# A change to a kernel

A Trainium2 kernel in Tile. Each change is traced through the code before it is run; then its result is given, and at the end why.

## The inputs

From the reference program:

~~~python
kernel_name = 'mk_conv_seq_d2_conv_nchw512_ba0c9a'
def setup_inputs(seed: int = 0):
    np.random.seed(seed)
    _w = jnp.asarray
    def _rec_inputs():
        import jax
        import jax.numpy as jnp
        _gk = jax.random.key(seed)
        x = -0.0003929 + 0.9999 * jax.random.normal(jax.random.fold_in(_gk, 1), (8, 512, 64, 64), jnp.float32)
        return x
    x = _rec_inputs()
    def _L0_conv_setup():
        import jax, jax.numpy as jnp
        import numpy as np
        B, C, H, W = (8, 512, 64, 64)
        K = 8
        def conv1x1(x, w, b):
            return jnp.einsum('bchw,oc->bohw', x, w) + b[None, :, None, None]
        def maxpool2x2(x):
            b, c, h, w = x.shape
            return x.reshape(b, c, h // 2, 2, w // 2, 2).max(axis=(3, 5))
        key = jax.random.key(seed)
        ks = jax.random.split(key, 9)
        Cqk, Cv = (C // K, C // 2)
        sc = lambda fan_in: 1.0 / np.sqrt(fan_in)
        return {'x': jax.random.normal(ks[0], (B, C, H, W), jnp.float32), 'Wf': jax.random.normal(ks[1], (Cqk, C), jnp.float32) * sc(C), 'bf': jnp.zeros((Cqk,), jnp.float32), 'Wg': jax.random.normal(ks[2], (Cqk, C), jnp.float32) * sc(C), 'bg': jnp.zeros((Cqk,), jnp.float32), 'Wh': jax.random.normal(ks[3], (Cv, C), jnp.float32) * sc(C), 'bh': jnp.zeros((Cv,), jnp.float32), 'Wv': jax.random.normal(ks[4], (C, Cv), jnp.float32) * sc(Cv), 'bv': jnp.zeros((C,), jnp.float32), 'gamma': jnp.float32(0.5)}
    _L0_conv_all = _L0_conv_setup()
    _L0_conv_in = {k: v for k, v in _L0_conv_all.items() if k in ('Wf', 'bf', 'Wg', 'bg', 'Wh', 'bh', 'Wv', 'bv', 'gamma', )}
    del _L0_conv_all
    def _L1_conv_setup():
        import jax, jax.numpy as jnp
        import numpy as np
        PARAM = 10.0
        EPS = 1e-10
        def delu(x):
            return PARAM * jax.nn.relu(x) + jnp.exp(PARAM * jnp.minimum(x, 0.0))
        key = jax.random.key(seed)
        ks = jax.random.split(key, 8)
        B, C, H, W = (8, 512, 64, 64)
        d = C // 8
        x = jax.random.normal(ks[0], (B, C, H, W), dtype=jnp.float32)
        wq = jax.random.normal(ks[1], (d, C), dtype=jnp.float32) * 0.02
        bq = jnp.zeros((d,), dtype=jnp.float32)
        wk = jax.random.normal(ks[2], (d, C), dtype=jnp.float32) * 0.02
        bk = jnp.zeros((d,), dtype=jnp.float32)
        wv = jax.random.normal(ks[3], (C, C), dtype=jnp.float32) * 0.02
        bv = jnp.zeros((C,), dtype=jnp.float32)
        gamma = jnp.zeros((1,), dtype=jnp.float32) + 0.5
        return {'x': x, 'wq': wq, 'bq': bq, 'wk': wk, 'bk': bk, 'wv': wv, 'bv': bv, 'gamma': gamma}
    _L1_conv_all = _L1_conv_setup()
    _L1_conv_in = {k: v for k, v in _L1_conv_all.items() if k in ('wq', 'bq', 'wk', 'bk', 'wv', 'bv', 'gamma', )}
    del _L1_conv_all
    return {
        "x": x,
        "L0_conv_Wf": _L0_conv_in["Wf"],
        "L0_conv_bf": _L0_conv_in["bf"],
        "L0_conv_Wg": _L0_conv_in["Wg"],
        "L0_conv_bg": _L0_conv_in["bg"],
        "L0_conv_Wh": _L0_conv_in["Wh"],
        "L0_conv_bh": _L0_conv_in["bh"],
        "L0_conv_Wv": _L0_conv_in["Wv"],
        "L0_conv_bv": _L0_conv_in["bv"],
        "L0_conv_gamma": _L0_conv_in["gamma"],
        "L1_conv_wq": _L1_conv_in["wq"],
        "L1_conv_bq": _L1_conv_in["bq"],
        "L1_conv_wk": _L1_conv_in["wk"],
        "L1_conv_bk": _L1_conv_in["bk"],
        "L1_conv_wv": _L1_conv_in["wv"],
        "L1_conv_bv": _L1_conv_in["bv"],
        "L1_conv_gamma": _L1_conv_in["gamma"],
    }
~~~

## The kernel

This version passes the check below. Parts that the changes do not touch are left out, as marked.

~~~python
from contextlib import ExitStack
import concourse.bass as bass
import concourse.tile as tile
from concourse import mybir
from concourse._compat import with_exitstack
from concourse.masks import make_identity
F32 = mybir.dt.float32
U16 = mybir.dt.uint16
AF = mybir.ActivationFunctionType
ALU = mybir.AluOpType
AX = mybir.AxisListType
PARAM = 10.0
EPS = 1e-10
P = 128
QP = 32
CH = 512
SAFE = -1.0
@with_exitstack
def tile_two_attention_blocks(
    ctx: ExitStack,
    tc: tile.TileContext,
    x: bass.AP,
# ... lines 23 to 39 left out
):
    nc = tc.nc
    B, C, H, W = x.shape
    N = H * W
    D = WfT.shape[1]
    CV = WhT.shape[1]
    KT = C // P
    VT = CV // P
    NCHUNK = N // CH
    M = N // 4
    MT = M // P
    NT = CH // P
    TOTAL = B * NCHUNK
    HN = CH // 2
# ... lines 54 to 56 left out
    const = ctx.enter_context(tc.tile_pool(name="const", bufs=1))
    w_fg = const.tile([P, KT, 2 * D], F32, name="w_fg")
    nc.scalar.dma_start(out=w_fg[:, :, 0:D], in_=WfT.rearrange("(k p) o -> p k o", p=P))
    nc.scalar.dma_start(out=w_fg[:, :, D : 2 * D], in_=WgT.rearrange("(k p) o -> p k o", p=P))
    w_h = const.tile([P, KT, CV], F32, name="w_h")
    nc.scalar.dma_start(out=w_h, in_=WhT.rearrange("(k p) o -> p k o", p=P))
    b_fg = const.tile([P, 1], F32, name="b_fg")
    nc.scalar.dma_start(out=b_fg[0:D], in_=bf.rearrange("(p o) -> p o", o=1))
    nc.scalar.dma_start(out=b_fg[D : 2 * D], in_=bg.rearrange("(p o) -> p o", o=1))
    b_h = const.tile([P, VT], F32, name="b_h")
    nc.scalar.dma_start(out=b_h, in_=bh.rearrange("(k p) -> p k", p=P))
    w_v = const.tile([P, VT, C], F32, name="w_v")
    b_v0 = const.tile([P, KT], F32, name="b_v0")
    g0 = const.tile([P, 1], F32, name="g0")
    w_kqk = const.tile([P, KT, 3 * D], F32, name="w_kqk")
    b_kq = const.tile([P, 2], F32, name="b_kq")
    b_v1 = const.tile([P, C], F32, name="b_v1")
    g1 = const.tile([P, 1], F32, name="g1")
    ident = const.tile([P, P], F32, name="ident")
    make_identity(nc, ident)
    two = const.tile([P, D], F32, name="two")
    nc.gpsimd.tensor_tensor(two, ident[:, 0:D], ident[:, D : 2 * D], ALU.add)
    ones = const.tile([P, P], F32, name="ones")
    nc.gpsimd.memset(ones, 1.0)
    kk = const.tile([P, CH], F32, name="kk")
    kb = const.tile([P, P], F32, name="kb")
    nc.gpsimd.memset(kb, 0.0)
    gb_v0 = const.tile([P, KT], F32, name="gb_v0")
    b10_kq = const.tile([P, 2], F32, name="b10_kq")
    def winograd_weights(name, a11, a12, a21, a22, shape):
        t = const.tile([P, 4] + shape, F32, name=name)
        s1, s2, s3, s4 = (t[:, i] for i in range(4))
        def form():
            nc.vector.tensor_tensor(s1, a21, a22, ALU.add)
            nc.vector.tensor_tensor(s2, s1, a11, ALU.subtract)
            nc.vector.tensor_tensor(s3, a11, a21, ALU.subtract)
            nc.vector.tensor_tensor(s4, a12, s2, ALU.subtract)
        return {1: a11, 2: a12, 3: s4, 4: a22, 5: s1, 6: s2, 7: s3}, form
# ... lines 95 to 117 left out
    def prepare_late():
        nc.vector.tensor_scalar(gb_v0, b_v0, g0, None, ALU.mult)
        nc.vector.tensor_scalar(w_v, w_v, g0, None, ALU.mult)
        form_w_v7()
        nc.vector.tensor_scalar(b10_kq, b_kq, PARAM, None, ALU.mult)
        nc.vector.tensor_scalar(b_v1, b_v1, g1, None, ALU.mult)
    chk = const.tile([P, 2, TOTAL], F32, name="chk")
    def half(e):
        return slice(e * D, (e + 1) * D)
    def run(ctx, general):
        xa = ctx.enter_context(tc.tile_pool(name="xa", bufs=1))
        xb = ctx.enter_context(tc.tile_pool(name="xb", bufs=1))
        yc = ctx.enter_context(tc.tile_pool(name="yc", bufs=2))
        image = ctx.enter_context(tc.tile_pool(name="image", bufs=2))
        fpool = ctx.enter_context(tc.tile_pool(name="fpool", bufs=9))
        qpool = ctx.enter_context(tc.tile_pool(name="qpool", bufs=5))
        work1 = ctx.enter_context(tc.tile_pool(name="work1", bufs=1))
        work = ctx.enter_context(tc.tile_pool(name="work", bufs=2))
        temp = ctx.enter_context(tc.tile_pool(name="temp", bufs=7))
        turned = ctx.enter_context(tc.tile_pool(name="turned", bufs=1))
        small = ctx.enter_context(tc.tile_pool(name="small", bufs=4))
        rows = ctx.enter_context(tc.tile_pool(name="rows", bufs=2, space=bass.MemoryType.DRAM))
        psum = ctx.enter_context(tc.tile_pool(name="psum", bufs=8, space=bass.MemoryType.PSUM))
        def bank(name):
            return psum.tile([P, CH], F32, tag="m", name=name)
        def scratch(name):
            return temp.tile([P, CH], F32, tag="t", name=name)
        def blocks(name, tag):
            return work1.tile([P, 4, HN], F32, tag=tag, name=name)
        LEAD = NCHUNK + 1
        x_a, x_b = {}, {}
        def load_a(a):
            b, j = divmod(a, NCHUNK)
            if a == LEAD - 2:
                x_a[a] = xb.tile([P, KT, CH], F32, tag="xb", name=f"xa_{a}")
            elif a < LEAD - 2 and a % 3 < 2:
                if a == 0:
                    x_a["early"] = work1.tile([P, 2, KT, CH], F32, tag="E", name="x_early")
                x_a[a] = x_a["early"][:, a % 3]
            else:
                x_a[a] = xa.tile([P, KT, CH], F32, tag="xa", name=f"xa_{a}")
            if a == 0:
                for k in range(KT):
                    nc.sync.dma_start(out=x_a[a][:, k, :], in_=xr[b, :, k, bass.ts(j, CH)])
            else:
                if a == 1:
                    nc.gpsimd.tensor_copy(x_a[a][0:1, 0, 0:1], w_fg[0:1, 0, 2 * D - 1 : 2 * D])
                nc.sync.dma_start(out=x_a[a], in_=xr[b, :, :, bass.ts(j, CH)])
        def waits(s):
            return TOTAL - NCHUNK <= s < TOTAL - 1
        def load_b(s):
            b, j = divmod(s, NCHUNK)
            if waits(s - 1) and s % 2:
                x_b[s] = xa.tile([P, KT, CH], F32, tag="xa", name=f"xb_{s}")
            else:
                x_b[s] = xb.tile([P, KT, CH], F32, tag="xb", name=f"xb_{s}")
            nc.sync.dma_start(out=x_b[s], in_=xr[b, :, :, bass.ts(j, CH)])
        st = {}
        fgs, fs, vps = {}, {}, {}
        th, hs, es, sums, totals, rq, rtots, te, os_, to = ({} for _ in range(10))
        pxs, x_last, stored, late = [], {}, {}, {}
        kTs, xTs, pks, qq, halves, turned_halves = ({} for _ in range(6))
        def pool(dst, src):
            nc.vector.tensor_reduce(
                dst.rearrange("p (a b) -> p a b", b=W // 2),
                src.rearrange("p (a r b c) -> p a b r c", r=2, b=W // 2, c=2),
                AX.XY, ALU.max,
            )
        def image_of(a):
            b, j = divmod(a, NCHUNK)
            if j == 0 and b not in st:
                st[b] = {
                    "g": image.tile([P, MT // 2, P], F32, tag="g", name=f"g_{b}"),
                    "vT": image.tile([P, MT, CV], F32, tag="vT", name=f"vT_{b}"),
                    "ks": image.tile([P, NCHUNK], F32, tag="ks", name=f"ks_{b}"),
                    "G": image.tile([P, C], F32, tag="G", name=f"G_{b}"),
                }
            return st[b]
        def a_fg(a, at, t, t_f):
            j = a % NCHUNK
            def product():
                fg = fgs[a] = bank(f"fg_{a}")
                for k in range(KT):
                    nc.tensor.matmul(
                        fg, w_fg[:, k, :], x_a[a][:, k, :], start=(k == 0), stop=(k == KT - 1)
                    )
            def out_g():
                gp = work1.tile([P, P], F32, tag="gp", name=f"gp_{a}")
                pool(gp[D : 2 * D, :], fgs[a][D : 2 * D, :])
                nc.vector.tensor_scalar(
                    image_of(a)["g"][half(j % 2), j // 2, :], gp[D : 2 * D, :], b_fg[D : 2 * D],
                    None, ALU.add,
                )
            def out_f():
                fg = fgs[a]
                f = fs[a] = fpool.tile([P, CH], F32, tag="f", name=f"f_{a}")
                for e in range(2):
                    nc.scalar.activation(f[half(e)], fg[0:D], AF.Identity, bias=b_fg[0:D])
            at(t, product)
            at(t_f, out_f)
            at(t + 3.5, out_g)
        def a_h(a, at, t_sums, t, t_out_3, t_pool):
            hk = KT // 2
            def sums_of_x():
                b11, b12, b21, b22 = (
                    x_a[a][:, bass.ts(i, hk), bass.ts(j, HN)] for i in range(2) for j in range(2)
                )
                ta, tb = blocks(f"tha_{a}", "T2"), blocks(f"thb_{a}", "T3")
                t1, t2, t3, t4 = (u[:, bass.ts(i, hk), :] for u in (ta, tb) for i in range(2))
                nc.gpsimd.tensor_tensor(t1, b12, b11, ALU.subtract)
                nc.gpsimd.tensor_tensor(t2, b22, t1, ALU.subtract)
                nc.gpsimd.tensor_tensor(t3, b22, b12, ALU.subtract)
                nc.gpsimd.tensor_tensor(t4, t2, b21, ALU.subtract)
                th[a] = {1: b11, 2: b21, 3: b22, 4: t4, 5: t1, 6: t2, 7: t3}
            m = {}
            def product(i):
                m[i] = bank(f"H{i}_{a}")[:, 0:HN]
                for k in range(hk):
                    nc.tensor.matmul(
                        m[i], w_h7[i][:, k, :], th[a][i][:, k, :], start=(k == 0), stop=(k == hk - 1)
                    )
            def copy_1():
                u = m["m1"] = scratch(f"h1_{a}")
                nc.scalar.copy(u[:, 0:HN], m[1])
            def out_1():
                h = hs[a] = blocks(f"h_{a}", "T4").rearrange("p (v j) n -> p v (j n)", v=VT)
                nc.vector.tensor_tensor(h[:, 0, 0:HN], m["m1"][:, 0:HN], m[2], ALU.add)
            def out_2():
                h, u, w = hs[a], m["m1"], scratch(f"h2_{a}")
                u2, u3 = u[:, HN:CH], w[:, 0:HN]
                nc.vector.tensor_tensor(u2, u[:, 0:HN], m[6], ALU.add)
                nc.vector.tensor_tensor(h[:, 0, HN:CH], u2, m[5], ALU.add)
                nc.vector.tensor_tensor(h[:, 0, HN:CH], h[:, 0, HN:CH], m[3], ALU.add)
                m["u2"], m["u3"] = u2, u3
            def out_3():
                h, u2, u3 = hs[a], m["u2"], m["u3"]
                nc.vector.tensor_tensor(u3, u2, m[7], ALU.add)
                nc.vector.tensor_tensor(h[:, 1, HN:CH], u3, m[5], ALU.add)
                nc.vector.tensor_tensor(h[:, 1, 0:HN], u3, m[4], ALU.subtract)
            def out_pool():
                vp = vps[a] = work1.tile([P, VT, P], F32, tag="vp", name=f"vp_{a}")
                for v in range(VT):
                    pool(vp[:, v, :], hs[a][:, v, :])
            at(t_sums, sums_of_x)
            for i, n in ((1, 0), (2, 2), (3, 3), (6, 5), (5, 6), (7, 7), (4, 8)):
                at(t + 0.86 * n, product, i)
            at(t + 2.0, copy_1)
            at(t + 4.45, out_1)
            at(t + 6.1, out_2)
            at(t_out_3, out_3)
            at(t_pool, out_pool)
        def bias_v(a):
            for v in range(VT):
                vp = vps[a][:, v, :]
                nc.scalar.activation(vp, vp, AF.Identity, bias=b_h[:, v : v + 1])
        def split_v(a):
            w = work1.tile([P, 2, CH], U16, tag="w0", name=f"wv_{a}").rearrange("p h n -> p (h n)")
            w = halves["v", a] = w[:, 0 : 2 * CV]
            w = w.rearrange("p (h v n) -> p h v n", h=2, v=VT)
            nc.scalar.copy(w, vps[a].bitcast(U16).rearrange("p v (n h) -> p h v n", h=2))
        def turn_v(a):
            u = work1.tile([P, 2 * NT, P], U16, tag="u0", name=f"uv_{a}")[:, 0 : 2 * VT, :]
            turned_halves["v", a] = u
            nc.sync.dma_start_transpose(out=u, in_=halves["v", a])
        def join_v(a):
            b, j = divmod(a, NCHUNK)
            v = st[b]["vT"][:, j, :].bitcast(U16).rearrange("p (v c h) -> p h v c", v=VT, h=2)
            nc.scalar.copy(v, turned_halves["v", a].rearrange("p (h v) c -> p h v c", h=2))
        def a_turn(a):
            b, j = divmod(a, NCHUNK)
            vT = bank(f"pvT_{a}")
            for v in range(VT):
                nc.tensor.transpose(vT[:, bass.ts(v, P)], vps[a][:, v, :], ident)
            nc.scalar.copy(st[b]["vT"][:, j, :], vT[:, 0:CV])
        def sums_of_v(b):
# ... lines 293 to 296 left out
            s1, s2, s3, s4 = (
                work1.tile([P, hm, P], F32, tag=f"S{i}", name=f"S{i}_{b}") for i in range(1, 5)
# ... lines 299 to 304 left out
        def weigh(s, i):
            g = st[s // NCHUNK]["g"]
            sc = [bank(f"s_{s}_{i}_{e}") for e in range(2)]
            for e in range(2):
                nc.tensor.matmul(sc[e], g[half(e), i, :], fs[s][half(e), :], start=True, stop=True)
            if i == 0:
                es[s] = work1.tile([P, MT, CH], F32, tag="E", name=f"E_{s}")
            for e in range(2):
                nc.scalar.activation(es[s][:, 2 * i + e, :], sc[e], AF.Exp)
        def weigh_general(s, t):
            g = st[s // NCHUNK]["g"]
            sc = [bank(f"s_{s}_{t}_{e}") for e in range(2)]
            for e in range(2):
                nc.tensor.matmul(
                    sc[e], fs[s][half(e), bass.ts(t, P)], g[half(e), :, :], start=True, stop=True
                )
            nmaxs = []
            for e in range(2):
                nmaxs.append(small.tile([P, 1], F32, tag="nmax", name=f"nmax_{s}_{t}_{e}"))
                nc.vector.tensor_reduce(nmaxs[e], sc[e], AX.X, ALU.max, negate=True)
            nc.vector.tensor_tensor(nmaxs[0], nmaxs[0], nmaxs[1], ALU.min)
            if t == 0:
                es[s] = work1.tile([P, MT, CH], F32, tag="E", name=f"E_{s}")
            for e in range(2):
                p = scratch(f"p_{s}_{t}_{e}")
                nc.scalar.activation(p, sc[e], AF.Exp, bias=nmaxs[0])
                tr = bank(f"tr_{s}_{t}_{e}").rearrange("p (i n) -> p i n", n=P)
                for i in range(MT // 2):
                    nc.tensor.transpose(tr[:, i, :], p[:, bass.ts(i, P)], ident)
                for i in range(MT // 2):
                    nc.vector.tensor_copy(es[s][:, 2 * i + e, bass.ts(t, P)], tr[:, i, :])
        def weigh_two(s, i):
            (weigh_general if general else weigh)(s, i)
            (weigh_general if general else weigh)(s, i + 1)
        def sum_of_e(s, m):
            if m == 2:
                r = sums[s] = work1.tile([P, 2, CH], F32, tag="r", name=f"r_{s}")
                nc.vector.tensor_tensor(r, es[s][:, 0:2, :], es[s][:, 2:4, :], ALU.add)
            elif m < MT:
                nc.vector.tensor_tensor(sums[s], sums[s], es[s][:, m : m + 2, :], ALU.add)
            else:
                r = sums[s]
                nc.vector.tensor_tensor(r[:, 0, :], r[:, 0, :], r[:, 1, :], ALU.add)
        def by_quarters(s):
            return 1 < s < TOTAL - NCHUNK
        def total(s):
            if not by_quarters(s):
                totals[s] = bank(f"tot_{s}")
                nc.tensor.matmul(totals[s], ones, sums[s][:, 0, :], start=True, stop=True)
                return
            pt = totals[s] = bank(f"tot_{s}")[:, 0:P]
            for i in range(NT):
                nc.tensor.matmul(
                    pt[bass.ts(i, QP), :], ones[:, 0:QP], sums[s][:, 0, bass.ts(i, P)],
                    start=True, stop=True,
                )
        def invert(s):
            if by_quarters(s):
                rq[s] = work1.tile([P, P], F32, tag="rq", name=f"rq_{s}")
            else:
                rq[s] = rtots[s] = bank(f"rtot_{s}") if s else scratch(f"rtot_{s}")
            nc.vector.reciprocal(rq[s], totals[s])
        def spread_inverses(s):
            d = rows.tile([NT, P], F32, tag="rd", name=f"rd_{s}")
            nc.sync.dma_start(out=d, in_=rq[s][0:P:QP, :])
            u = rtots[s] = scratch(f"rb_{s}")
            nc.sync.dma_start(out=u, in_=d.rearrange("(o i) n -> o (i n)", o=1).to_broadcast([P, CH]))
        def keep_inverses(s):
            u, rtots[s] = rtots[s], bank(f"rtot_{s}")
            nc.scalar.copy(rtots[s], u)
        def look(s):
            pt = totals[s]
            nc.scalar.activation(pt, pt, AF.Copy, accum_out=chk[:, 0, s : s + 1])
            nc.scalar.activation(pt, rq[s], AF.Copy, accum_out=chk[:, 1, s : s + 1])
        def block(s, i, j):
            return es[s][:, bass.ts(i, MT // 2), bass.ts(j, HN)]
        def normalize_block(s, i, j):
            b = block(s, i, j)
            r = rtots[s][:, bass.ts(j, HN)].unsqueeze(1).to_broadcast([P, MT // 2, HN])
            nc.vector.tensor_tensor(b, b, r, ALU.mult)
        def sums_of_e(s, i):
            if i == 1:
                te[s] = {1: block(s, 0, 0), 2: block(s, 1, 0), 3: block(s, 1, 1)}
                te[s][5] = blocks(f"T1_{s}", "T1")
                nc.vector.tensor_tensor(te[s][5], block(s, 0, 1), block(s, 0, 0), ALU.subtract)
            elif i == 2:
                te[s][6] = blocks(f"T2_{s}", "T2")
                nc.vector.tensor_tensor(te[s][6], block(s, 1, 1), te[s][5], ALU.subtract)
            elif i == 3:
                te[s][7] = blocks(f"T3_{s}", "T3")
                nc.vector.tensor_tensor(te[s][7], block(s, 1, 1), block(s, 0, 1), ALU.subtract)
            else:
                te[s][4] = blocks(f"T4_{s}", "T4")
                nc.vector.tensor_tensor(te[s][4], te[s][6], block(s, 1, 0), ALU.subtract)
        def attend(s, at, ts):
            v7, hm, m = st[s // NCHUNK]["v7"], MT // 2, {}
            def product(i):
                m[i] = bank(f"M{i}_{s}")[:, 0:HN]
                for k in range(hm):
                    nc.tensor.matmul(
                        m[i], v7[i][:, k, :], te[s][i][:, k, :], start=(k == 0), stop=(k == hm - 1)
                    )
                if i == 1:
                    m["m1"] = scratch(f"m1_{s}")
                    nc.scalar.copy(m["m1"][:, 0:HN], m[1])
            def out_2():
                o = os_[s] = work1.tile([P, VT, CH], F32, tag="o", name=f"o_{s}")
                nc.vector.tensor_tensor(o[:, 0, 0:HN], m["m1"][:, 0:HN], m[2], ALU.add)
            def out_6():
                m["u3"] = scratch(f"u3_{s}")
                m["u2"] = m["m1"][:, HN:CH]
                nc.vector.tensor_tensor(m["u2"], m["m1"][:, 0:HN], m[6], ALU.add)
            def out_5():
                o = os_[s]
                nc.vector.tensor_tensor(o[:, 0, HN:CH], m["u2"], m[5], ALU.add)
                nc.vector.tensor_tensor(o[:, 0, HN:CH], o[:, 0, HN:CH], m[3], ALU.add)
                to[s] = blocks(f"to_{s}", "T1")
                nc.vector.tensor_tensor(to[s][:, 0], o[:, 0, HN:CH], o[:, 0, 0:HN], ALU.subtract)
            def out_7():
                o, u3 = os_[s], m["u3"][:, 0:HN]
                nc.vector.tensor_tensor(u3, m["u2"], m[7], ALU.add)
                nc.vector.tensor_tensor(o[:, 1, HN:CH], u3, m[5], ALU.add)
            def out_4():
                o, u3 = os_[s], m["u3"][:, 0:HN]
                nc.vector.tensor_tensor(o[:, 1, 0:HN], u3, m[4], ALU.subtract)
                nc.vector.tensor_tensor(to[s][:, 1], o[:, 1, HN:CH], to[s][:, 0], ALU.subtract)
                nc.vector.tensor_tensor(to[s][:, 2], o[:, 1, HN:CH], o[:, 0, HN:CH], ALU.subtract)
                nc.vector.tensor_tensor(to[s][:, 3], to[s][:, 1], o[:, 1, 0:HN], ALU.subtract)
            outs = {2: out_2, 6: out_6, 5: out_5, 7: out_7, 4: out_4}
            for i, (t, t_out) in ts.items():
                at(t, product, i)
                if i in outs:
                    at(t_out, outs[i])
        def project(s, at, t, t_store):
            m = {}
            def of_x(i, j):
                return x_b[s][:, 2 * i : 2 * i + 2, bass.ts(j, HN)]
            def product(i):
                o, u = os_[s], to[s]
                b = {
                    1: o[:, 0, 0:HN], 2: o[:, 1, 0:HN], 3: o[:, 1, HN:CH],
                    4: u[:, 3], 5: u[:, 0], 6: u[:, 1], 7: u[:, 2],
                }[i]
                more = i in (6, 5, 3)
                if not more:
                    m[i] = bank(f"N{i}_{s}").rearrange("p (k n) -> p k n", k=2)
                a = m[1] if more else m[i]
                for k in range(2):
                    nc.tensor.matmul(
                        a[:, k, :], w_v7[i][:, bass.ts(k, P)], b, start=not more and k == 0,
                        stop=True, skip_group_check=more or k > 0,
                    )
            def evict(ij):
                u = scratch(f"n{ij[0]}{ij[1]}_{s}").rearrange("p (k n) -> p k n", k=2)
                for k in range(2):
                    c = 2 * ij[0] + k
                    nc.scalar.activation(
                        u[:, k, :], m[1][:, k, :], AF.Identity, bias=gb_v0[:, c : c + 1]
                    )
                nc.gpsimd.tensor_tensor(of_x(*ij), of_x(*ij), u, ALU.add)
            def add(ij, i, op):
                nc.vector.tensor_tensor(of_x(*ij), of_x(*ij), m[i], op)
            def add_rest():
                for k in range(2):
                    x = x_b[s][:, k, HN:CH]
                    nc.vector.scalar_tensor_tensor(
                        x, m[1][:, k, :], gb_v0[:, k : k + 1], x, ALU.add, ALU.add
                    )
            def store():
                b, j = divmod(s, NCHUNK)
                nc.sync.dma_start(out=outr[b, :, :, bass.ts(j, CH)], in_=x_b[s])
# ... lines 476 to 487 left out
        def features(s):
            e = s % 2
            pk = bank(f"pk_{s}")
            for i in range(KT):
                nc.tensor.matmul(
                    pk, w_kqk[:, i, e * D : (e + 2) * D], x_b[s][:, i, :],
                    start=(i == 0), stop=(i == KT - 1),
                )
            pks[s] = pk
        def features_exp(s):
            e, pk = s % 2, pks[s]
            ex, r = pks[s] = scratch(f"e_{s}"), scratch(f"r_{s}")
            nc.scalar.activation(ex, pk, AF.Exp, bias=b10_kq[:, e : e + 1], scale=PARAM)
            nc.scalar.activation(r, pk, AF.Relu, bias=b10_kq[:, e : e + 1], scale=PARAM)
        def features_sum(s):
            b, j = divmod(s, NCHUNK)
            ex, r = pks[s]
            if j % 2 == 0:
                qq[s // 2] = qpool.tile([P, CH], F32, tag="qq", name=f"qq_{s // 2}")
            nc.vector.scalar_tensor_tensor(
                kk, ex, 1.0, r, ALU.min, ALU.add, accum_out=st[b]["ks"][:, j : j + 1]
            )
        def copy_q(s):
            q = half(1 - s % 2)
            nc.scalar.copy(qq[s // 2][q, :], kk[q, :])
        def split_k(s):
            k = half(s % 2)
            w = halves["k", s] = work1.tile([P, 2, CH], U16, tag="w2", name=f"wk_{s}")
            nc.scalar.copy(w[k], kk[k].bitcast(U16).rearrange("p (n h) -> p h n", h=2))
        def turn_k_halves(s):
            u = work1.tile([P, 2 * NT, P], U16, tag="u2", name=f"uk_{s}")
            u = u.rearrange("p i c -> p (i c)")[:, 0 : 2 * NT * D]
            u = turned_halves["k", s] = u.rearrange("p (i c) -> p i c", c=D)
            w = halves["k", s][half(s % 2)]
            nc.sync.dma_start_transpose(out=u, in_=w.rearrange("p h n -> p (h n)"))
        def join_k(s):
            kT = kTs[s] = work.tile([P, NT, D], F32, tag="kT", name=f"kT_{s}")
            nc.gpsimd.tensor_copy(
                kT.bitcast(U16).rearrange("p t (c h) -> p h t c", h=2),
                turned_halves["k", s].rearrange("p (h t) c -> p h t c", h=2),
            )
        def split_x(s, k):
            w = halves[s, k] = work1.tile([P, 2, CH], U16, tag=f"w{k}", name=f"w_{s}_{k}")
            nc.scalar.copy(w, x_b[s][:, k, :].bitcast(U16).rearrange("p (n h) -> p h n", h=2))
        def turn_halves(s, k):
            u = turned_halves[s, k] = work1.tile(
                [P, 2 * NT, P], U16, tag=f"u{k}", name=f"u_{s}_{k}"
            )
            nc.sync.dma_start_transpose(out=u, in_=halves[s, k].rearrange("p h n -> p (h n)"))
        def join_x(s, k):
            if s not in xTs:
                xTs[s] = turned.tile([P, NT, C], F32, tag="xT", name=f"xT_{s}")
            v = xTs[s].bitcast(U16).rearrange("p t (k c h) -> p k h t c", k=KT, h=2)
            u = turned_halves[s, k].rearrange("p (h t) c -> p h t c", h=2)
            nc.scalar.copy(v[:, k], u)
        def turn_x(s):
            pxs[:] = [bank(f"px_{s}_{t}") for t in range(NT)]
            for t in range(NT):
                for k in range(KT):
                    nc.tensor.transpose(pxs[t][:, bass.ts(k, P)], x_b[s][:, k, bass.ts(t, P)], ident)
        def copy_x(s):
            xTs[s] = turned.tile([P, NT, C], F32, tag="xT", name=f"xT_{s}")
            for t in range(NT):
                if t < NT // 2:
                    nc.vector.tensor_copy(xTs[s][:, t, :], pxs[t])
                else:
                    nc.scalar.copy(xTs[s][:, t, :], pxs[t])
        def turn_k(s):
            pt = bank(f"pkT_{s}").rearrange("p (t n) -> p t n", n=P)
            for t in range(NT):
                nc.tensor.transpose(pt[:, t, :], kk[:, bass.ts(t, P)], ident)
            kTs[s] = work.tile([P, NT, D], F32, tag="kT", name=f"kT_{s}")
            nc.scalar.copy(kTs[s], pt[:, :, half(s % 2)])
# ... lines 561 to 563 left out
            def product():
                pg = m["pg"] = bank(f"pg_{s}")
                for t in range(NT):
                    nc.tensor.matmul(
                        pg[half(t % 2), :], kTs[s][:, t, :], xTs[s][:, t, :],
                        start=(t < 2), stop=(t >= NT - 2),
                    )
            def out():
                if j == 0:
                    nc.vector.tensor_copy(G, m["pg"])
                else:
                    nc.vector.tensor_tensor(G, G, m["pg"], ALU.add)
            at(t, product)
            at(t_out, out)
        def load_wv1(b):
            if b < B - 1:
                w = yc.tile([P, KT, C], F32, tag="y", name=f"w_v1_{b}")
            else:
                w = image.tile([P, KT, C], F32, tag="vT", name=f"w_v1_{b}")
            st[b]["w_v1"] = w
            nc.sync.dma_start(out=w, in_=wv1r)
        def start_kb(b):
            s = st[b]
            kp = small.tile([P, 1], F32, tag="kp", name=f"kp_{b}")
# ... lines 588 to 590 left out
            kx = small.tile([P, 1], F32, tag="kx", name=f"kx_{b}")
            nc.vector.tensor_copy(kx[0:D], kp[D : 2 * D])
            nc.vector.tensor_copy(kx[D : 2 * D], kp[0:D])
            ksum = s["ksum"] = image.tile([P, 1], F32, tag="ksum", name=f"ksum_{b}")
# ... lines 595 to 599 left out
        def turn_G(b, at, t):
            s = st[b]
            def product():
                pt = bank(f"pGT_{b}").rearrange("p (k d) -> p k d", d=P)[:, :, 0:D]
                for k in range(KT):
                    nc.tensor.matmul(
                        pt[:, k, :], s["G"][:, bass.ts(k, P)], two, start=True, stop=True
                    )
                gT = s["gT"] = work1.tile([P, KT, D], F32, tag="gT", name=f"gT_{b}")
                nc.scalar.mul(gT, pt, g1)
            at(t, product)
        def make_KV(b, at, t, t_out):
            s = st[b]
            hc = C // 2
            def product():
                pkv = s["pkv"] = bank(f"pkv_{b}")
                for k in range(KT):
                    for h in range(2):
                        nc.tensor.matmul(
                            pkv[half(h), 0:hc], s["gT"][:, k, :], s["w_v1"][:, k, bass.ts(h, hc)],
                            start=(k == 0), stop=(k == KT - 1),
                        )
            def out():
                kv = s["kv"] = work1.tile([P, C], F32, tag="kv", name=f"kv_{b}")
                for h in range(2):
                    c = bass.ts(h, hc)
                    nc.vector.scalar_tensor_tensor(
                        kv[half(h), c], b_v1[half(h), c], s["ksum"][half(h)], s["pkv"][half(h), 0:hc],
                        ALU.mult, ALU.add,
                    )
                nc.gpsimd.tensor_copy(kv[half(1), 0:hc], kv[half(0), 0:hc])
                nc.vector.tensor_copy(kv[half(0), hc:C], kv[half(1), hc:C])
            at(t, product)
            at(t_out, out)
        def normalize(pair, at, t, t_invert, t_out):
            m = {}
            def product():
                pd = m["pd"] = bank(f"pd_{pair}")[:, 0:P]
                for i in range(NT):
                    nc.tensor.matmul(
                        pd[bass.ts(i, QP), :], kb[:, D - QP // 2 : D + QP // 2],
                        qq[pair][:, bass.ts(i, P)], start=True, stop=True,
                    )
            def inversion():
                rd = work1.tile([P, P], F32, tag="rq", name=f"rq_pd_{pair}")
                nc.vector.reciprocal(rd, m["pd"])
                d = rows.tile([2 * NT, P], F32, tag="rn", name=f"rn_{pair}_row")
                nc.sync.dma_start(out=d, in_=rd[0 : P : QP // 2, :])
                rn = m["rn"] = scratch(f"rn_{pair}")
                for e in range(2):
                    row = d.rearrange("(i e) n -> e i n", e=2)[e : e + 1]
                    nc.sync.dma_start(
                        out=rn[half(e)].rearrange("p (i n) -> p i n", n=P),
                        in_=row.to_broadcast([D, NT, P]),
                    )
            def out():
                nc.vector.tensor_tensor(qq[pair], qq[pair], m["rn"], ALU.mult)
# ... lines 657 to 659 left out
        def finish(pair, ks, at, t, t_out):
            b, jp = divmod(pair, NCHUNK // 2)
            m = {}
            def product():
                kv = st[b]["kv"]
                y = m["y"] = yc.tile([P, 2, 2, CH], F32, tag="y", name=f"y_{pair}_{ks[0]}")
                for i, k in enumerate(ks):
                    for e in range(2):
                        pa = bank(f"pa_{pair}_{k}_{e}")
                        hf = half(1 - e)
                        nc.tensor.matmul(
                            pa, kv[hf, bass.ts(k, P)], qq[pair][hf, :], start=True, stop=True
                        )
                        nc.scalar.copy(y[:, i, e, :], pa)
            def out():
                nc.gpsimd.dma_start(
                    out=outr[b, :, ks[0] : ks[0] + 2, bass.ts(jp, 2 * CH)],
                    in_=m["y"].rearrange("p k e n -> p k (e n)"), accum_op=ALU.add,
                )
            at(t, product)
            if t_out is None:
                late["out"] = out
            else:
                at(t_out, out)
        def place(s, *tiles):
            b, j = divmod(s, NCHUNK)
            x_last[s] = []
            for t in tiles:
                k, n = len(x_last[s]), t.shape[1]
                nc.sync.dma_start(out=t, in_=outr[b, :, k : k + n, bass.ts(j, CH)])
                stored.setdefault(s, []).append((t, k, n))
                x_last[s] += [t[:, i, :] for i in range(n)]
        def place_first(s):
            place(s, *(fpool.tile([P, 1, CH], F32, tag="f", name=f"x1_{s}_{k}") for k in range(KT)))
        def place_small(s, tag):
            place(s, *(
                work1.tile([P, 1, CH], F32, tag=f"{tag}{k}", name=f"x1_{s}_{k}") for k in range(KT)
            ))
        def place_half(s, *tags):
            place(s, *(work1.tile([P, 2, CH], F32, tag=t, name=f"x1_{s}_{t}") for t in tags))
        def place_two(s):
            e = work1.tile([P, MT, CH], F32, tag="E", name=f"x1_{s}")
            place(s, e[:, 0:KT, :])
            place(s + 1, e[:, KT:MT, :])
        def divisors(pair):
            if "d" not in late:
                late["d"] = bank("d").rearrange("p (i t e) -> p i t e", t=NT, e=2)[:, 0 : NCHUNK // 2]
            for t in range(NT):
                nc.tensor.matmul(
                    late["d"][:, pair % (NCHUNK // 2), t, :], qq[pair][:, bass.ts(t, P)],
                    kb[:, 0:P:D], start=True, stop=True,
                )
        def invert_divisors(n):
            if n == 0:
                late["rd"] = small.tile([P, NCHUNK // 2, NT, 2], F32, tag="rd", name="rd")
            i = slice(2 * n, 2 * n + 2)
            nc.vector.reciprocal(late["rd"][:, i], late["d"][:, i])
        def spread(pair):
            u = scratch(f"u_{pair}")
            r = late["rd"][:, pair % (NCHUNK // 2)].rearrange("p t e -> p (t e)")
            nc.scalar.copy(
                u.rearrange("p (i d) -> p i d", d=D), r.unsqueeze(2).to_broadcast([P, 2 * NT, D])
            )
            sp = late[pair] = bank(f"sp_{pair}")
            for t in range(NT):
                nc.tensor.transpose(sp[:, bass.ts(t, P)], u[:, bass.ts(t, P)], ident)
        def scale(pair):
            nc.vector.tensor_tensor(qq[pair], qq[pair], late[pair], ALU.mult)
# ... lines 728 to 742 left out
        def store_last(pair, h):
            for s in (2 * pair, 2 * pair + 1):
                b, j = divmod(s, NCHUNK)
                for t, k, n in stored[s]:
                    if n == KT:
                        t, k, n = t[:, bass.ts(h, KT // 2), :], h * KT // 2, KT // 2
                    if k // (KT // 2) == h:
                        nc.sync.dma_start(out=outr[b, :, k : k + n, bass.ts(j, CH)], in_=t)
        def step(s):
            here, after = 0 <= s < TOTAL, 0 <= s + 1 < TOTAL
            a = s + LEAD
            b, j = divmod(s, NCHUNK)
            b_c = b - 1
# ... lines 756 to 758 left out
            def at(t, fn, *args):
                work.append((t, len(work), fn, args))
            if here and s <= TOTAL - NCHUNK:
                at(0.5, load_b, s)
            if TOTAL - NCHUNK <= s < TOTAL - 1:
                at(24.9, load_b, s + 1)
            if 0 <= a and a + 2 < LEAD:
                at(0.0, load_a, a + 2)
            if LEAD <= a + 1 < TOTAL:
                at(38.5, load_a, a + 1)
            if c_here and here and j == 0:
                at(0.6, load_wv1, b_c)
            if here:
                attend(s, at, {
                    1: (0.0, None), 2: (1.7, 3.5), 3: (3.9, None), 6: (14.4, 16.1), 5: (16.2, 20.5),
                    7: (17.9, 21.8), 4: (19.6, 22.5),
                })
                at(-0.6, sums_of_e, s, 3)
                at(0.3, sums_of_e, s, 4)
            if 0 <= s - 1 < TOTAL:
                late_k = waits(s - 1)
                if late_k:
# ... lines 781 to 783 left out
                    at(26.25, copy_q, s - 1)
                elif here:
                    at(0.1, copy_q, s - 1)
                else:
                    at(-0.5, features_exp, s - 1)
                    at(-0.4, features_sum, s - 1)
                    at(-0.39, copy_q, s - 1)
                if late_k:
                    for i, k in enumerate((2, 3, 0, 1)):
                        at(13.2 + 0.1 * i, join_x, s - 1, k)
                elif here:
                    at(-0.45, join_x, s - 1, 3)
                    at(1.8, join_x, s - 1, 0)
                    at(2.3, join_x, s - 1, 1)
                if here:
                    if late_k:
                        at(29.3, turn_k, s - 1)
                    else:
                        at(3.6, join_k, s - 1)
                if here:
                    gather(s - 1, at, *((30.9, 32.6) if late_k else (12.6, 13.5)))
            if c_here and here and j == 0:
                at(0.2, start_kb, b_c)
                turn_G(b_c, at, 21.2 if a < TOTAL else 19.5)
                if a >= TOTAL:
                    make_KV(b_c, at, 21.4, 24.2)
            if s == TOTAL - NCHUNK:
                at(8.0, late["out"])
            if c_here and here and j == 1 and a <= TOTAL:
                make_KV(b_c, at, 5.5, 5.55)
            if c_here and here and j == 0:
                normalize(pair, at, 12.65, 13.7, 38.6)
            if c_here and here and j % 2 == 1 and j < NCHUNK - 1:
                normalize(pair + 1, at, 12.65, 13.7, 38.6)
            if c_here and here and j % 2 == 1:
                cover = a == TOTAL
                finish(pair, (0, 1), at, 21.4 if cover else 9.2, 24.9 if cover else 22.6)
                finish(pair, (2, 3), at, 32.4 if cover else 10.9, None if cover else 22.7)
            if 0 <= a < TOTAL:
                a_h(a, at, 19.7, 29.1, 38.2 if here else 36.9, 38.4 if here else 37.8)
                a_fg(a, at, 21.3, 28.35 if here and j == 0 else 26.0)
            if 0 <= a - 1 < TOTAL:
                at(18.5, bias_v, a - 1)
                early = a == NCHUNK
                if early:
                    at(24.9, a_turn, a - 1)
                else:
                    at(18.6, split_v, a - 1)
                    at(18.7, turn_v, a - 1)
                    at(32.0, join_v, a - 1)
                if a % NCHUNK == 0:
                    at(25.0 if early else 39.0, sums_of_v, (a - 1) // NCHUNK)
            if s == -2:
                at(31.2, weigh_two, 0, 0)
                at(31.3, weigh_two, 0, 2)
                for m, t in ((2, 33.6), (4, 33.7), (6, 35.3), (8, 35.4)):
                    at(t, sum_of_e, 0, m)
            if after:
                n = s + 1
                if here:
                    at(5.7, weigh_two, n, 0)
                    at(7.5, weigh_two, n, 2)
                    for m, t in ((2, 9.3), (4, 10.6), (6, 11.8), (8, 13.1)):
                        at(t, sum_of_e, n, m)
                if not here:
                    t, t_invert = 24.85, 24.86
                elif s == 0 or a == TOTAL:
                    t, t_invert = 21.2, 22.6
                elif a > TOTAL and s % 2 == 0:
                    t, t_invert = 19.55, 19.6
                else:
                    t, t_invert = 16.1 if j % 2 == 1 and c_here else 17.85, 18.0
                at(t, total, n)
                at(t_invert, invert, n)
                if by_quarters(n):
                    at(18.01, spread_inverses, n)
                    at(23.0, keep_inverses, n)
                if not general:
                    at(28.4 if t_invert > 22 else 21.5, look, n)
                at(24.3 if here else 24.87, normalize_block, n, 0, 1)
                at(26.0, normalize_block, n, 0, 0)
                at(27.3, normalize_block, n, 1, 1)
                at(29.2, normalize_block, n, 1, 0)
                at(33.6, sums_of_e, n, 1)
                at(36.0, sums_of_e, n, 2)
            if here:
                project(s, at, 24.8, 37.6)
                if not waits(s):
                    at(35.0, features, s)
                    if s < TOTAL - 1:
                        at(37.2, features_exp, s)
                        at(37.3, features_sum, s)
                        at(37.4, split_k, s)
                        at(37.5, turn_k_halves, s)
                if s < TOTAL - 1:
                    for i, k in enumerate((2, 3, 0, 1)):
                        at(33.8 + i, split_x, s, k)
                        at(33.9 + i, turn_halves, s, k)
                    if not waits(s):
                        at(37.35, join_x, s, 2)
                else:
                    at(40.4, turn_x, s)
            if not general and s == -LEAD:
                at(0.1, load_late)
            if not general and s == -5:
                at(0.0, prepare_late)
            first = TOTAL - NCHUNK
            if s == TOTAL - 4:
                at(30.0, load_wv1, B - 1)
            if s == TOTAL - 2:
                at(37.3, place_first, first)
            if s == TOTAL - 1:
                at(0.7, place_small, first + 1, "w")
                at(5.0, place_small, first + 2, "u")
                at(22.0, place_half, first + 3, "T2", "T3")
                at(22.1, place_two, first + 5)
                at(36.9, place_half, first + 4, "T1", "T4")
            if s == TOTAL:
                pairs = [first // 2 + i for i in range(NCHUNK // 2)]
                x_last[s - 1] = [x_b[s - 1][:, k, :] for k in range(KT)]
# ... lines 904 to 927 left out
                        at(8.5 + 4 * i + 2 * h, store_last, p, h)
            for _, _, fn, args in sorted(work, key=lambda w: w[:2]):
                fn(*args)
        load_a(0)
        load_a(1)
        for s in range(-LEAD, TOTAL + 1):
            step(s)
    ENGINES = {
# ... lines 936 to 938 left out
    with ExitStack() as stack, tc.manual_schedule(engines=ENGINES):
        run(stack, general=False)
    least = const.tile([P, 1], F32, name="least")
    good = const.tile([P, 2 * TOTAL], F32, name="good")
    nc.vector.tensor_scalar(good, chk.rearrange("p c s -> p (c s)"), SAFE, None, ALU.is_lt)
    nc.vector.tensor_reduce(least, good, AX.X, ALU.min)
    with tc.tile_pool(name="row", bufs=1, space=bass.MemoryType.PSUM) as last:
        row = last.tile([1, P], F32, name="row")
        nc.tensor.transpose(row, least, ident)
        nc.vector.tensor_reduce(least[0:1], row, AX.X, ALU.min)
    bad = const.tile([1, 1], mybir.dt.int32, name="bad")
    nc.vector.tensor_scalar(bad, least[0:1], 0.5, None, ALU.is_lt)
    again = nc.values_load(bad, min_val=0, max_val=1, skip_runtime_bounds_check_because="0 or 1")
    with tc.If(again > 0):
        with ExitStack() as stack, tc.manual_schedule(engines=ENGINES):
            run(stack, general=True)
_TURNED = ["L0_conv_Wf", "L0_conv_Wg", "L0_conv_Wh", "L0_conv_Wv", "L1_conv_wq", "L1_conv_wk", "L1_conv_wv"]
_INS = [
# ... lines 957 to 960 left out
_OUT = ((8, 512, 64, 64), "float32")
def kernel(**inputs):
# ... lines 963 to 967 left out
    for name in _INS:
# ... lines 969 to 975 left out
        args.append(
            nc.dram_tensor(f"in_{name}_dram", a.shape, mybir.dt.from_np(a.dtype), kind="ExternalInput").ap()
        )
    dt = mybir.dt.from_np(_np.dtype(_OUT[1]))
    args.append(nc.dram_tensor("out_0_dram", _OUT[0], dt, kind="ExternalOutput").ap())
# ... lines 981 to 985 left out
~~~

## The check

Each version is built for the chip and then run in the instruction-level simulator with its race detector on. The run must end, and the outputs must be finite and agree with the reference within bounds. A version can fail by a data race, a semaphore race, a deadlock, NaN or inf, wrong values, a read of memory that it has not written, or a refusal by the build. The simulator fills memory that was never written with NaN and refuses most reads of bytes that still belong to an earlier tile. Tile gives a tile its slot at its first write; tiles of one tag take their slots in the order in which the code first writes them, while other ready work may be reordered; a deadlock over slots is found when the kernel is built.

## Change 1, to the kernel above

~~~diff
--- before.py
+++ after.py
@@ -193,7 +193,7 @@
                     "G": image.tile([P, C], F32, tag="G", name=f"G_{b}"),
                 }
             return st[b]
-        def a_fg(a, at, t, t_f):
+        def a_fg(a, at, t, t_f, t_g):
             j = a % NCHUNK
             def product():
                 fg = fgs[a] = bank(f"fg_{a}")
@@ -215,7 +215,7 @@
                     nc.scalar.activation(f[half(e)], fg[0:D], AF.Identity, bias=b_fg[0:D])
             at(t, product)
             at(t_f, out_f)
-            at(t + 3.5, out_g)
+            at(t_g, out_g)
         def a_h(a, at, t_sums, t, t_out_3, t_pool):
             hk = KT // 2
             def sums_of_x():
@@ -265,7 +265,10 @@
             at(t + 4.45, out_1)
             at(t + 6.1, out_2)
             at(t_out_3, out_3)
-            at(t_pool, out_pool)
+            if t_pool is None:
+                late["pool", a] = out_pool
+            else:
+                at(t_pool, out_pool)
         def bias_v(a):
             for v in range(VT):
                 vp = vps[a][:, v, :]
@@ -346,7 +349,7 @@
                 r = sums[s]
                 nc.vector.tensor_tensor(r[:, 0, :], r[:, 0, :], r[:, 1, :], ALU.add)
         def by_quarters(s):
-            return 1 < s < TOTAL - NCHUNK
+            return s < TOTAL - NCHUNK
         def total(s):
             if not by_quarters(s):
                 totals[s] = bank(f"tot_{s}")
@@ -362,13 +365,20 @@
             if by_quarters(s):
                 rq[s] = work1.tile([P, P], F32, tag="rq", name=f"rq_{s}")
             else:
-                rq[s] = rtots[s] = bank(f"rtot_{s}") if s else scratch(f"rtot_{s}")
+                rq[s] = rtots[s] = bank(f"rtot_{s}")
             nc.vector.reciprocal(rq[s], totals[s])
         def spread_inverses(s):
             d = rows.tile([NT, P], F32, tag="rd", name=f"rd_{s}")
             nc.sync.dma_start(out=d, in_=rq[s][0:P:QP, :])
             u = rtots[s] = scratch(f"rb_{s}")
             nc.sync.dma_start(out=u, in_=d.rearrange("(o i) n -> o (i n)", o=1).to_broadcast([P, CH]))
+        def spread_now(s):
+            rtots[s] = bank(f"rtot_{s}")
+            for i in range(NT):
+                row = ident[:, i * QP : i * QP + 1].to_broadcast([P, P])
+                nc.tensor.matmul(
+                    rtots[s][:, bass.ts(i, P)], row, rq[s], start=True, stop=True
+                )
         def keep_inverses(s):
             u, rtots[s] = rtots[s], bank(f"rtot_{s}")
             nc.scalar.copy(rtots[s], u)
@@ -769,10 +779,14 @@
             if c_here and here and j == 0:
                 at(0.6, load_wv1, b_c)
             if here:
-                attend(s, at, {
+                ts = {
                     1: (0.0, None), 2: (1.7, 3.5), 3: (3.9, None), 6: (14.4, 16.1), 5: (16.2, 20.5),
                     7: (17.9, 21.8), 4: (19.6, 22.5),
-                })
+                }
+                if s == 0:
+                    ts.update({5: (4.0, 4.6), 6: (4.1, 4.5), 7: (4.2, 4.7), 4: (4.3, 4.8)})
+                    at(0.2, late["pool", LEAD - 1])
+                attend(s, at, ts)
                 at(-0.6, sums_of_e, s, 3)
                 at(0.3, sums_of_e, s, 4)
             if 0 <= s - 1 < TOTAL:
@@ -820,19 +834,23 @@
                 finish(pair, (0, 1), at, 21.4 if cover else 9.2, 24.9 if cover else 22.6)
                 finish(pair, (2, 3), at, 32.4 if cover else 10.9, None if cover else 22.7)
             if 0 <= a < TOTAL:
-                a_h(a, at, 19.7, 29.1, 38.2 if here else 36.9, 38.4 if here else 37.8)
-                a_fg(a, at, 21.3, 28.35 if here and j == 0 else 26.0)
+                a_h(
+                    a, at, 19.7, 29.1, 38.2 if here else 36.9,
+                    None if s in (-2, -1) else 38.4 if here else 37.8,
+                )
+                a_fg(a, at, 21.3, 28.35 if here and j == 0 else 26.0, 29.0 if s == -1 else 24.8)
             if 0 <= a - 1 < TOTAL:
-                at(18.5, bias_v, a - 1)
                 early = a == NCHUNK
+                at(25.0 if early else 18.5, bias_v, a - 1)
                 if early:
-                    at(24.9, a_turn, a - 1)
+                    at(24.87, late["pool", a - 1])
+                    at(29.2, a_turn, a - 1)
                 else:
                     at(18.6, split_v, a - 1)
                     at(18.7, turn_v, a - 1)
                     at(32.0, join_v, a - 1)
                 if a % NCHUNK == 0:
-                    at(25.0 if early else 39.0, sums_of_v, (a - 1) // NCHUNK)
+                    at(29.25 if early else 39.0, sums_of_v, (a - 1) // NCHUNK)
             if s == -2:
                 at(31.2, weigh_two, 0, 0)
                 at(31.3, weigh_two, 0, 2)
@@ -847,7 +865,9 @@
                         at(t, sum_of_e, n, m)
                 if not here:
                     t, t_invert = 24.85, 24.86
-                elif s == 0 or a == TOTAL:
+                elif s == 0:
+                    t, t_invert = 25.7, 25.75
+                elif a == TOTAL:
                     t, t_invert = 21.2, 22.6
                 elif a > TOTAL and s % 2 == 0:
                     t, t_invert = 19.55, 19.6
@@ -855,15 +875,16 @@
                     t, t_invert = 16.1 if j % 2 == 1 and c_here else 17.85, 18.0
                 at(t, total, n)
                 at(t_invert, invert, n)
-                if by_quarters(n):
+                if n < 2:
+                    at(27.4 if n else 29.15, spread_now, n)
+                elif by_quarters(n):
                     at(18.01, spread_inverses, n)
                     at(23.0, keep_inverses, n)
                 if not general:
                     at(28.4 if t_invert > 22 else 21.5, look, n)
-                at(24.3 if here else 24.87, normalize_block, n, 0, 1)
-                at(26.0, normalize_block, n, 0, 0)
-                at(27.3, normalize_block, n, 1, 1)
-                at(29.2, normalize_block, n, 1, 0)
+                ts = {0: (29.2, 29.3, 33.5, 33.52), 1: (27.45, 27.5, 28.7, 29.2)}
+                for i, t in zip((1, 0, 3, 2), ts.get(n, (24.3, 26.0, 27.3, 29.2))):
+                    at(t, normalize_block, n, i // 2, i % 2)
                 at(33.6, sums_of_e, n, 1)
                 at(36.0, sums_of_e, n, 2)
             if here:
@@ -928,6 +949,10 @@
                         at(8.5 + 4 * i + 2 * h, store_last, p, h)
             for _, _, fn, args in sorted(work, key=lambda w: w[:2]):
                 fn(*args)
+        if not general:
+            busy = bank("busy")[:, 0:P]
+            for _ in range(36):
+                nc.tensor.matmul(busy, ones, ones, start=True, stop=True)
         load_a(0)
         load_a(1)
         for s in range(-LEAD, TOTAL + 1):
~~~

### Trace

**Step 1, the hunks in order.**
- `a_fg` gains `t_g`, the time of `out_g` (tag `gp`, `g_{b}`, bank `fg_{a}`).
- `a_h` may store `out_pool` in `late["pool", a]` (tags `T4`, `vp`).
- `by_quarters` is now true for s = 0 and 1: totals become [128,128] and inverses go to SBUF tag `rq`.
- `invert` loses its scratch case (tag `t`).
- `spread_now` is new: four matmuls from `ident` and `rq[s]` into a new bank.
- `attend` at s = 0 gets earlier times, with the delayed pool at 0.2.
- The calls of `a_h` and `a_fg` get new times. `bias_v`, `a_turn` and `sums_of_v` move at a = 8.
- `total`/`invert` for n = 1 move to 25.7/25.75. Spreading and normalizing are retimed for n = 0 and 1.
- 36 matmuls go into a bank `busy`.

Constants: TOTAL 64, NCHUNK 8, LEAD 9, KT 4, MT 8, NT 4, D 64, HN 256; a = s + 9.

**Step 2, `t_g`.** For most steps 24.8 replaces 21.3 + 3.5. A tie with `project` at 24.8 could resolve differently, but `out_g` reads only `fgs[a]` and `b_fg`, neither of which `project` touches. At s = -1 it is 29.0, so `fg_8` lives from 21.3 to 29.0. Does anything need `st[1]`, which `image_of(8)` creates there, earlier? `a_turn(7)` and `sums_of_v(0)` use `st[0]`; `join_v(8)` comes in step 0 at 32.0. `weigh(0, ...)` at s = -2, 31.2 needs g_0 up to a = 7, written at 24.8 of the same step. Nothing reads too soon.

**Step 3, delayed pools.** Steps -2 and -1 pass `None`, storing keys 7 and 8. Step -1 (`early`, a = 8) looks up 7; step 0 looks up `LEAD - 1` = 8. Both keys were stored one step before the lookup.

Is `h_7` (tag `T4`, one slot) overwritten before its pool at step -1, 24.87? Other `T4` writers are `sums_of_e(s, 4)`, which needs `here`, and `out_1` of a = 8 at 29.1 + 4.45 = 33.55. Both are later. Is `h_8` intact until step 0, 0.2? `T4_0` is first written by `at(0.3, sums_of_e, s, 4)`, after 0.2. The order holds by 0.1.

**Step 4, tag `vp`.** `vp_6` is last read by `split_v(6)` in step -2. `vp_7` is written at 24.87, biased at 25.0, transposed at 29.2 in step -1. `vp_8` is written at step 0, 0.2, then read by `bias_v` 18.5 and `split_v` 18.6. `vp_9` comes at 38.4. Every successor is written after its predecessor's last reader. The raw value is pooled before the bias is applied, as required.

**Step 5, `sums_of_v(0)`.** It sits at 29.25, after `a_turn` at 29.2 writes vT j = 7. Step 0 reads `v7` when `attend` is called, one step later. The body is partly left out; the printed order gives it the complete vT.

**Step 6, the quarter layout.** `total(0)` writes `pt[bass.ts(i, QP), :]` for i = 0..3: partitions 0–31, 32–63, 64–95, 96–127, all 128. Each uses `start=True`; by the Trainium skill's PSUM page the clear is per bank × quadrant, and nothing accumulates across these groups. `rq[0]` is [128,128] in SBUF, so it is a legal matmul operand. `look` copies `totals` and `rq`, both [128,128], with no shape mismatch.

**Step 7, `spread_now` by hand.** The stationary operand is column 32i of `ident` repeated 128 times; moving is `rq`. out[m,n] = Σp ident[p,32i]·rq[p,n] = rq[32i,n]. For i = 0, 1, 2, 3 this picks partitions 0, 32, 64, 96, each holding the inverse for query columns 128i..128i+127, and writes columns 128i..128i+127. That is the layout `normalize_block` reads through `bass.ts(j, HN)`.

Do repeated `start=True` matmuls in one bank destroy earlier columns? They clear bits, not data, and each column range is written once. Could an unwritten row give 0·NaN? All 128 rows of `rq` are written by `reciprocal`. The stationary step of 0 lies in the free dimension, with dim 0 stepping one row; the skill's partition rule is met, and it states no rule against a repeated free element. Four outputs of 128 fp32 fill exactly one 2 KiB bank.

**Step 8, order for n = 0 and 1.** Step -1: total 24.85, invert 24.86, look 28.4, spread 29.15, normalize 29.2, 29.3, 33.5, 33.52, `sums_of_e(0,1)` 33.6. Step 0: total 25.7, invert 25.75, spread 27.4, normalize 27.45, 27.5, 28.7, 29.2, look 28.4, sums 33.6. The zip over (1,0,3,2) gives blocks (0,1), (0,0), (1,1), (1,0): all four, once each. Tag `rq`: both readers of `rq_0` precede `rq_1`; `rq_2` is a step later. For n ≥ 2 the old calls remain.

**Step 9, early `attend` at s = 0.** Products: 1 at 0.0, 2 at 1.7, 3 at 3.9, 5 at 4.0, 6 at 4.1, 7 at 4.2, 4 at 4.3. Their operands: T1_0 and T2_0 from step -1, T3_0 at -0.6, T4_0 at 0.3. Outs: 2 at 3.5, 6 at 4.5 (sets `u2`, `u3`), 5 at 4.6, 7 at 4.7, 4 at 4.8. Each name exists when read. `to_0` takes tag `T1` in `out_5`; the last reader of `T1_0` is product 5 at 4.0. `E_1` comes at 5.7, after products 1–3 have read the blocks of E_0. The next `T1` is at 33.6; project's exact times are partly left out, but its base and that writer are unmoved.

**Step 10, PSUM slots, eight.** Step 0 at 4.3 holds M3, M5, M6, M7, M4: five. Around 27.4: fg_9 (until 28.35), tot_1 (until 28.4), rtot_1, and at most N1, N2, N4, N7: seven. At 29.1 H1 arrives with fg and tot already read: five. Step -1 at 33.4: rtot_0, H2, H3, H6: four. At 29.2: H1, rtot_0, pvT. In the general run, weigh_general adds two score banks and a `tr` at 5.7, when the M banks have already been read. No allocation precedes the reader that frees its slot. Scratch use falls by one tile.

**Step 11, `busy`.** One bank is written 36 times by TensorE from `ones`, which gpsimd's memset fills earlier. Nothing reads it, so it frees after the last matmul. These writes, from one engine in queue order and all with the same stationary operand, do not collide.

**Step 12, numbers and the second run.** `SAFE = -1.0` with positive sums makes `good` zero, so the general run also executes. Its dictionaries are created inside `run`, and steps 3–10 hold for it too.

**Step 13, weighing.** No fault was found. The riskiest new access is `out_pool` of a = 8 reading `h_8` in step 0, closed by 0.2 preceding `at(0.3, sums_of_e, s, 4)`. Next is the repeated stationary column, legal as far as the printed rules go. The forecast is that the version passes.

Verdict before the run: it passes the check (chance of passing: 89 in 100).

### Result

The version passed the check.

## Why change 1 passed

A near version deadlocked:

~~~text
DeadlockException: Deadlock detected!
Tile tha_9_897 (needed by I-899, InstTensorTensor from kernel.py::227) is waiting for a slot of tag 'T2' of pool 'work1' (bufs=1); all of that tag's slots are held by T2_0_794.
Tile T4_0_810 (needed by I-811, InstTensorTensor from kernel.py::408) is waiting for a slot of tag 'T4' of pool 'work1' (bufs=1); all of that tag's slots are held by h_8_777.
If the tiles on a line above must be live at the same time, raise bufs= for their tag or give some of them another tag.
  line 1006, in kernel: with tile.TileContext(nc) as tc:
~~~

From that version to this one:

~~~diff
--- before.py
+++ after.py
@@ -786,5 +786,5 @@
                 if s == 0:
                     ts.update({5: (4.0, 4.6), 6: (4.1, 4.5), 7: (4.2, 4.7), 4: (4.3, 4.8)})
-                    at(3.6, late["pool", LEAD - 1])
+                    at(0.2, late["pool", LEAD - 1])
                 attend(s, at, ts)
                 at(-0.6, sums_of_e, s, 3)
~~~

The tightest place is tag `T4` in `work1`, which has one slot. At the start of step 0 it holds `h_8`, because the change postpones that tile's pooling. `at(0.3, sums_of_e, s, 4)` first writes `T4_0`, which needs the same slot, so `h_8` must have had its last reader by then. `at(0.2, late["pool", LEAD - 1])` puts the pooling just ahead; both are Vector instructions.

The near version had 3.6 there. The sorted work list then issued the write of `T4_0` before `out_pool` read `h_8`. The message reports this: `T4_0_810` waits while `h_8_777` holds the slot. `h_8` cannot be released before its pooling, and the pooling likely stands behind the blocked subtraction in the Vector order. The other line follows: `T2_0` is read by that same subtraction, `te[s][6]` minus a block, and by product 6, so `T2_0_794` stays held and `tha_9_897` waits.

The deciding rule comes from the code and the stated slot rule: with one slot, an old tile's last reader that is on the same manually ordered engine as the new tile's first write must be issued before that write. Tile finds this while building, so the near version gives no program. A chip run of the passing version was not run.

The trace in hindsight. Step 3 decided it, naming the 0.1 margin between pooling and `T4_0`; step 13 repeated it as the riskiest access. One statement there is false: "Other `T4` writers are" lists two, but `place_half(first + 4, "T1", "T4")` at s = TOTAL - 1 also writes that tag. It comes far later and harms nothing. The recounted banks agree: five at 4.3, at most seven near 27.4, four at 33.4. Steps 5, 9 and 10 rest partly on left-out lines of `sums_of_v` and `project`. The pass settles, for the simulator, the repeated stationary column of step 7 and, for the build, the bank pressure of step 10.

To carry over. When a reader is postponed past its step in a manually ordered kernel, find the next first write of its tile's one-slot tag and, where both are on the same engine, check that the reader is issued before it.
